# A change to a kernel

A Trainium2 kernel in raw Bass. Each change is traced through the code before it is run; then its result is given, and at the end why.

## The inputs

The reference program's inputs, by name, type and shape:

~~~text
x: float32 [32, 256, 512]
adj: float32 [256, 256]
L0_gnn_wq: float32 [256]
L0_gnn_wk: float32 [256]
L0_gnn_bm: float32 [256]
L1_gnn_W_lang: float32 [512, 512]
L1_gnn_W_grav: float32 [512, 512]
L1_gnn_W_V: float32 [512, 512]
L1_gnn_W_O: float32 [512, 512]
L1_gnn_gate_logit: float32 []
L1_gnn_log_sigma: float32 []
L2_gnn_bias: float32 [512]
L3_gnn_W_lang: float32 [512, 512]
L3_gnn_W_grav: float32 [512, 512]
L3_gnn_W_V: float32 [512, 512]
L3_gnn_W_O: float32 [512, 512]
L3_gnn_gate_logit: float32 []
L3_gnn_log_sigma: float32 []
~~~

## The kernel

This version passes the check below. Parts that the changes do not touch are left out, as marked.

~~~python
from contextlib import ExitStack
import concourse.bass as bass
from concourse import mybir
from concourse.alu_op_type import AluOpType as ALU
F32 = mybir.dt.float32
F32R = mybir.dt.float32r
# ... lines 7 to 17 stand in the diff
    NT = nodes // P
    FT = feats // P
    TURNS = batches // 2
    x_tiles = x.rearrange("b (t p) n -> p (b t) n", p=P)
    out_tiles = out.rearrange("b (t p) n -> p (b t) n", p=P)
    ctx = ExitStack()
    with ctx:
        def sbuf(name, shape, dtype=F32):
            return ctx.enter_context(nc.sbuf_tensor(name, shape, dtype))
        def sem(name):
            return ctx.enter_context(nc.semaphore(name))
        def sems(name):
            return [sem(f"{name}{s}") for s in range(2)]
        ident = sbuf("ident", [P, P])
        ones = sbuf("ones", [P, 1])
        adj_rhs_hi = sbuf("adj_rhs_hi", [P, NT, nodes + 2], F32R)
        adj_rhs_lo = sbuf("adj_rhs_lo", [P, NT, nodes + 2], F32R)
        adj_off = sbuf("adj_off", [P, NT, nodes])
        w2_hi = sbuf("w2_hi", [P, NT, nodes], F32R)
        w2_lo = sbuf("w2_lo", [P, NT, nodes], F32R)
        bm_col = sbuf("bm_col", [P, NT])
        bias2_row = sbuf("bias2_row", [P, U])
# ... lines 40 to 46 stand in the diff
        w_lo = [{k: sbuf(f"w{l}{k}_lo", [P, FT, U], F32R) for k in names} for l in range(2)]
        full = [sbuf(f"full{s}", [P, 8, U]) for s in range(2)]
        X = [f[:, 0:2, :] for f in full]
        CUR = [f[:, 2:4, :] for f in full]
        M = [f[:, 4:8, :] for f in full]
        XS = [sbuf(f"xs{s}", [P, 4, U], F32R) for s in range(2)]
        ZS = [sbuf(f"zs{s}", [P, 8, U], F32R) for s in range(2)]
        VS = [sbuf(f"vs{s}", [P, 4, U], F32R) for s in range(2)]
        qk = [sbuf(f"qk{s}", [P, FT, 2]) for s in range(2)]
        qmax_col = [sbuf(f"qmax_col{s}", [P, 1]) for s in range(2)]
        qmax = [sbuf(f"qmax{s}", [P, 1]) for s in range(2)]
        dq = [sbuf(f"dq{s}", [P, FT]) for s in range(2)]
        a_col = [sbuf(f"a_col{s}", [P, FT]) for s in range(2)]
        b_col = [sbuf(f"b_col{s}", [P, FT]) for s in range(2)]
        rsum = [sbuf(f"rsum{s}", [P, FT]) for s in range(2)]
# ... lines 62 to 64 left out
        veps = [sbuf(f"veps{s}", [P, NT]) for s in range(2)]
        rstd = [sbuf(f"rstd{s}", [P, NT]) for s in range(2)]
        diag = [sbuf(f"diag{s}", [P, 2, NT]) for s in range(2)]
        sq_l = [sbuf(f"sq_l{s}", [P, NT]) for s in range(2)]
        rnq = [sbuf(f"rnq{s}", [P, 2, NT]) for s in range(2)]
        gbias = [sbuf(f"gbias{s}", [P, NT]) for s in range(2)]
# ... lines 71 to 77 stand in the diff
        def cut(t, a, b, width):
# ... lines 79 to 91 stand in the diff
        KTL = [cut(t, 1, 2, nodes) for t in ZS]
        def plain(ap):
            return ap.bitcast(F32)
        def halves(row):
            return row.rearrange("p (t m) -> p t m", m=nodes)
        def squares(row):
            return row.rearrange("p (t m) -> p t m", m=P)
        x_loaded = sems("x_loaded")
        xh_ready = sems("xh_ready")
        xl_ready = sems("xl_ready")
        yt_done = sems("yt_done")
        yth_ready = sems("yth_ready")
        ytl_ready = sems("ytl_ready")
        kmat_ready = sems("kmat_ready")
        kb_done = sems("kb_done")
        dq_ready = sems("dq_ready")
        rows_ready = sems("rows_ready")
        cols_exp = sems("cols_exp")
        rows_exp = sems("rows_exp")
        btmp_ready = sems("btmp_ready")
        att_ready = sems("att_ready")
        ath_ready = sems("ath_ready")
        atl_ready = sems("atl_ready")
        att_sum = sems("att_sum")
        s_done = sems("s_done")
        agg_done = sems("agg_done")
        smat_ready = sems("smat_ready")
        rb_done = sems("rb_done")
        rrow_ready = sems("rrow_ready")
        scaled_ready = sems("scaled_ready")
# ... lines 122 to 127 stand in the diff
        ht_done = sems("ht_done")
        hth_ready = sems("hth_ready")
        htl_ready = sems("htl_ready")
        z_done = sems("z_done")
        zh_ready = sems("zh_ready")
# ... lines 133 to 136 left out
        vl_ready = sems("vl_ready")
        sq_ready = sems("sq_ready")
        rn_ready = sems("rn_ready")
        mat_ready = sems("mat_ready")
        bc_done = sems("bc_done")
# ... lines 142 to 149 stand in the diff
        ktl_ready = sems("ktl_ready")
        kv_done = sems("kv_done")
        x2h_ready = sems("x2h_ready")
        x2l_ready = sems("x2l_ready")
        l2_done = sems("l2_done")
# ... lines 155 to 175 left out
        adj_nat = half[3][:, 0, :].rearrange("p (t m) -> p t m", m=nodes)
        adj_rhs = full[1][:, 5:7, 0:nodes + 2]
        w2_full = half[3][:, 3, :].rearrange("p (t m) -> p t m", m=nodes)
# ... lines 179 to 181 left out
        def _(sp):
            sp.dma_start(adj_nat, adj.rearrange("(t p) m -> p t m", p=P)).then_inc(adj_loaded, 16)
            for c in range(NT):
                sp.dma_start(adj_rhs[:, c, nodes:nodes + 1],
                             wq[c * P:(c + 1) * P].unsqueeze(1)).then_inc(adj_loaded, 16)
                sp.dma_start(adj_rhs[:, c, nodes + 1:nodes + 2],
# ... lines 188 to 193 left out
            for l, (g, sg) in enumerate(((gate1, sigma1), (gate3, sigma3))):
# ... lines 195 to 205 left out
            def store(s, j):
                sp.wait_ge(cur_ready[s], j * 8 + 8)
                sp.dma_start(out_tiles[:, bass.ds((j * 2 + s) * NT, NT), :], CUR[s]).then_inc(stored[s], 16)
# ... lines 209 to 211 left out
            with sp.Fori(0, TURNS - 1) as i:
                for s in range(2):
                    sp.wait_ge(res_ready[s], i * 8 + 2)
# ... lines 215 to 222 left out
        def _(pe):
            mm = nc.tensor.matmul
            def product(dst, terms, late=1, wait=None):
                early = [(a[0], a[2]) for a in terms] + [(a[1], a[2]) if late else (a[0], a[3]) for a in terms]
                last = [(a[0], a[3]) if late else (a[1], a[2]) for a in terms]
                for n, (a, b) in enumerate(early):
                    mm(dst, a, b, start=(n == 0), stop=False)
                if wait:
                    pe.wait_ge(*wait)
                for n, (a, b) in enumerate(last):
                    ins = mm(dst, a, b, start=False, stop=(n == len(last) - 1))
                return ins
            def flip(dst, src):
                return mm(dst, src, ident[:], is_transpose=True, start=True, stop=True)
            pe.wait_ge(ident_ready, 1)
            pe.wait_ge(adj_loaded, 16 * 5)
            for c in range(NT):
                for o in range(NT):
                    last = flip(psum[1][:, 3, c * nodes + o * P:c * nodes + (o + 1) * P],
                                adj_nat[:, o, c * P:(c + 1) * P])
            last.then_inc(adj_t_done, 1)
            for q, (kind, l, src) in enumerate(jobs):
# ... lines 245 to 252 left out
                for t in range(FT):
                    dst = psum[q % 2][:, t, :]
                    for e in range(FT):
                        if kind == "vo":
                            last = mm(dst, src[:, e, t * P:(t + 1) * P], o_transposed[l][:, e, :],
                                      start=(e == 0), stop=(e == FT - 1))
                        else:
                            last = flip(dst[:, e * P:(e + 1) * P], src[:, e, t * P:(t + 1) * P])
# ... lines 261 to 288 stand in the diff
            def softmax_sums(s, j):
                pe.wait_ge(att_sum[s], j * 3 + 3)
                for t in range(FT):
                    last = mm(psum[s][:, 2, t:t + 1], ATT[s][3][:, t * P:(t + 1) * P], ones[:],
                              start=True, stop=True)
                last.then_inc(s_done[s], 1)
            def sum_rows(s, j):
                pe.wait_ge(smat_ready[s], j + 1)
                for t in range(FT):
                    last = flip(psum[s][:, 1, t * P:(t + 1) * P], squares(M[s][:, 3, :])[:, t, :])
                last.then_inc(rb_done[s], 1)
            def transpose_x(s, j, l):
                for n in range(NT):
                    pe.wait_ge(cur_ready[s], j * 8 + (4 * l + n + 1))
                    for d in range(FT):
                        c = (d % 2) * nodes + n * P
                        last = flip(psum[s][:, 1 + d // 2, c:c + P], CUR[s][:, n, d * P:(d + 1) * P])
                        if n == NT - 1 and d % 2:
                            last.then_inc(ht_done[s], 1)
            def project(s, j, l, kind, e):
                if kind == 0 and e == 0:
                    pe.wait_ge(hth_ready[s], j * 4 + (2 * l + 2))
                bank = (3, 0, 1, 2)[2 * kind + e // 2]
                wh, wl = w_hi[l]["lg"[kind]], w_lo[l]["lg"[kind]]
                cols = slice(e * P, (e + 1) * P)
                last = product(psum[s][:, bank, (e % 2) * nodes:(e % 2 + 1) * nodes],
                               [(wh[:, d, cols], wl[:, d, cols], HTH[s][:, d, :], HTL[s][:, d, :])
                                for d in range(FT)],
                               wait=(htl_ready[s], j * 4 + (2 * l + 2)) if kind == 0 and e == 0 else None)
                if e % 2:
                    last.then_inc(z_done[s], 1)
            def gram(s, j, l, kind, n):
# ... lines 321 to 325 left out
                hi = [(zh[:, e, cols], zh[:, e, :]) for e in range(FT)]
                lo = [p for e in range(FT) for p in ((zh[:, e, cols], zl[:, e, :]), (zl[:, e, cols], zh[:, e, :]))]
                for i, (a, b) in enumerate(hi + lo):
                    if n == 0 and i == len(hi):
                        pe.wait_ge(zl_ready[s], j * 8 + (4 * l + 2 * kind + 2))
                    last = mm(psum[s][:, (3, 1)[kind], n * nodes:(n + 1) * nodes], a, b,
                              start=(i == 0), stop=(i == 3 * FT - 1))
                if n == NT - 1:
                    last.then_inc(gram_done[s], 1)
            def values(s, j, l, n):
                cols = slice(n * P, (n + 1) * P)
                wh, wl = w_hi[l]["vo"], w_lo[l]["vo"]
                product(psum[s][:, 2 * n, :],
                        [(HTH[s][:, d, cols], HTL[s][:, d, cols], wh[:, d, :], wl[:, d, :])
                         for d in range(FT)]).then_inc(v_done[s], 1)
            def norm_rows(s, j, l):
                pe.wait_ge(mat_ready[s], j * 2 + (l + 1))
                pe.wait_ge(vl_ready[s], j * 4 + (2 * l + 1))
# ... lines 344 to 351 stand in the diff
                                    halves(M[s][:, 0, :])[:, n, m * P:(m + 1) * P])
                last.then_inc(kt_done[s], 1)
            def mix_values(s, j, l):
                pe.wait_ge(kth_ready[s], j * 2 + (l + 1))
                pe.wait_ge(vl_ready[s], j * 4 + (2 * l + 2))
                for n in range(NT):
                    cols = slice(n * P, (n + 1) * P)
                    product(psum[s][:, n, :],
                            [(KTH[s][:, m, cols], KTL[s][:, m, cols], VH[s][:, m, :], VL[s][:, m, :])
                             for m in range(NT)],
                            late=0, wait=(ktl_ready[s], j * 2 + (l + 1)) if n == 0 else None).then_inc(kv_done[s], 1)
            def layer2(s, j):
                pe.wait_ge(x2h_ready[s], j * 2 + 2)
                for m in range(NT):
                    cols = slice(m * P, (m + 1) * P)
                    product(psum[s][:, 2 + m, :],
                            [(w2_hi[:, n, cols], w2_lo[:, n, cols], XH[s][:, n, :], XL[s][:, n, :])
                             for n in range(NT)],
                            wait=(x2l_ready[s], j * 2 + 2) if m == 0 else None).then_inc(l2_done[s], 1)
# ... lines 371 to 377 stand in the diff
            def middle_slot(s, js, l, r, jr):
                norm_rows(r, jr, 0)
                for e in range(FT):
                    project(s, js, l, 0, e)
                transpose_k(r, jr, 0)
                project(s, js, l, 1, 0)
                mix_values(r, jr, 0)
                for e in range(1, FT):
                    project(s, js, l, 1, e)
# ... lines 387 to 389 left out
                gram(s, js, l, 1, 0)
                gram(s, js, l, 1, 1)
                values(s, js, l, 0)
                transpose_x(r, jr, 1)
                values(s, js, l, 1)
# ... lines 395 to 419 stand in the diff
                    sum_rows(r, jn)
                values(s, js, l, 0)
                values(s, js, l, 1)
                if jn is not None:
                    transpose_x(r, jn, 0)
            def tail(r, j):
                norm_rows(r, j, 1)
                transpose_k(r, j, 1)
                mix_values(r, j, 1)
# ... lines 429 to 441 left out
        def _(act):
            def run(dst, src, func=ACT.Copy, **kw):
                return nc.scalar.activation(dst, src, func, **kw)
            act.wait_ge(small_loaded, 16 * 7)
            for l in range(2):
                run(gate_tmp[:, l, 0:1], gate_in[:, l, 0:1], ACT.Exp, scale=-1.0).then_inc(gate_exp, 1)
                run(inv_s2[l][:], gate_in[:, l, 1:2], ACT.Exp, scale=-2.0).then_inc(gate_exp, 1)
            for q, (kind, l, _) in enumerate(jobs):
                if kind == "o":
                    continue
                for t in range(FT):
                    act.wait_ge(prep_pe, 4 * q + t + 1)
                    run(w_hi[l][kind][:, t, :], psum[q % 2][:, t, :]).then_inc(prep_hi, 1)
            def split_x(s, j):
                act.wait_ge(x_loaded[s], j * 16 + 16)
# ... lines 457 to 483 stand in the diff
            def relu_rows(s, j):
                for o in range(NT):
                    act.wait_ge(scaled_ready[s], j * 2 + (o + 1))
                    run(M[s][:, 1 + o, :], M[s][:, 1 + o, :], ACT.Relu,
                        bias=bm_col[:, o:o + 1]).then_inc(relu_ready[s], 1)
            def split_xt(s, j, l):
                for h in range(2):
                    act.wait_ge(ht_done[s], j * 4 + (2 * l + h + 1))
                    run(XH[s][:, h, :], psum[s][:, 1 + h, :]).then_inc(hth_ready[s], 1)
            def split_z(s, j, l, kind, part):
                act.wait_ge(z_done[s], j * 8 + (4 * l + 2 * kind + part + 1))
                run(ZS[s][:, 4 * kind + part, :],
                    psum[s][:, (3, 0, 1, 2)[2 * kind + part], :]).then_inc(zh_ready[s], 1)
            def split_v(s, j, l, n):
                act.wait_ge(v_done[s], j * 4 + (2 * l + n + 1))
                run(VH[s][:, n, :], psum[s][:, 2 * n, :]).then_inc(vh_ready[s], 1)
            def sq_row(s, j, l):
                act.wait_ge(bc_done[s], j * 2 + (l + 1))
                run(M[s][:, 3, 0:nodes], psum[s][:, 0, nodes:2 * nodes]).then_inc(sqrow_ready[s], 1)
            def gauss(s, j, l):
                act.wait_ge(dist_ready[s], j * 2 + (l + 1))
                m = halves(M[s][:, 1, :])
# ... lines 506 to 517 stand in the diff
            def split_x2(s, j):
# ... lines 519 to 538 stand in the diff
            def middle_slot(s, js, l, r, jr):
# ... lines 540 to 546 stand in the diff
                split_x2(r, jr)
                split_z(s, js, l, 1, 1)
                split_v(s, js, l, 0)
# ... lines 550 to 574 stand in the diff
                split_v(s, js, l, 1)
                if jn is not None:
                    split_xt(r, jn, 0)
# ... lines 578 to 584 stand in the diff
            with act.Fori(0, TURNS - 1) as i:
                middle_slot(1, i, 0, 0, i)
                middle_slot(0, i, 1, 1, i)
                seam_slot(1, i, 1, 0, i, i + 1)
                seam_slot(0, i + 1, 0, 1, i, i + 1)
# ... lines 590 to 595 left out
        def _(dve):
            tt = nc.vector.tensor_tensor
            ts = nc.vector.tensor_scalar
            stt = nc.vector.scalar_tensor_tensor
            links = [0, 0]
            def own(s, j, ins):
                links[s] += 1
                ins.then_inc(dve_link[s], 1)
                dve.wait_ge(dve_link[s], j * DVE_LINKS + links[s])
            def low(dst, src, hi):
                return tt(dst, src, plain(hi), ALU.subtract)
            prep = [0]
            def link(ins):
                prep[0] += 1
                ins.then_inc(prep_link, 1)
                dve.wait_ge(prep_link, prep[0])
# ... lines 612 to 616 left out
            nc.vector.tensor_copy(adj_rhs[:, :, 0:nodes],
                                  psum[1][:, 3, :].rearrange("p (t m) -> p t m", m=nodes))
            nc.vector.tensor_copy(adj_off[:], adj_nat)
            link(tt(w2_full, adj_nat, adj_nat, ALU.mult))
            for t in range(NT):
                blk = slice(t * P, (t + 1) * P)
                tt(w2_full[:, t, blk], w2_full[:, t, blk], ident[:], ALU.add)
                link(tt(scratch[t], adj_nat[:, t, blk], ident[:], ALU.mult))
                link(tt(adj_off[:, t, blk], adj_nat[:, t, blk], scratch[t], ALU.subtract))
            nc.vector.tensor_copy(adj_rhs_hi[:], adj_rhs)
            link(nc.vector.tensor_copy(w2_hi[:], w2_full))
            low(adj_rhs_lo[:], adj_rhs, adj_rhs_hi[:])
            low(w2_lo[:], w2_full, w2_hi[:]).then_inc(adj_prep, 1)
# ... lines 630 to 639 stand in the diff
                    src = psum[q % 2][:, t, :]
                    if kind == "o":
                        dve.wait_ge(prep_pe, 4 * q + t + 1)
                        nc.vector.tensor_copy(o_transposed[l][:, t, :], src).then_inc(prep_out, 1)
                    else:
                        hi += 1
                        dve.wait_ge(prep_hi, hi)
                        low(w_lo[l][kind][:, t, :], src, w_hi[l][kind][:, t, :]).then_inc(prep_out, 1)
            def norm_stats(s, j, layer):
                for n in range(NT):
                    dve.wait_ge(res_ready[s], j * 8 + (2 * layer + n + 1))
                    ins = nc.vector.bn_stats(stats[s][:, n, :], CUR[s][:, n, :])
                ins.then_inc(stats_ready[s], 1)
                dve.wait_ge(stats_ready[s], j * 4 + (layer + 1))
# ... lines 654 to 660 stand in the diff
                for n in range(NT):
                    ins = ts(CUR[s][:, n, :], CUR[s][:, n, :], mv[s][:, n, 0:1], rstd[s][:, n:n + 1],
# ... lines 663 to 670 stand in the diff
                nc.vector.tensor_copy(squares(M[s][:, 2, :]), qk[s][:, :, 1:2].to_broadcast([P, FT, P]))
                nc.vector.tensor_copy(M[s][:, 3, 0:P],
                                      qmax_col[s][:].to_broadcast([P, P])).then_inc(kmat_ready[s], 1)
            def softmax_args(s, j):
# ... lines 675 to 694 stand in the diff
                nc.vector.tensor_copy(squares(M[s][:, 3, :]),
                                      rsum[s][:].unsqueeze(2).to_broadcast([P, FT, P])).then_inc(smat_ready[s], 1)
            def scale_agg(s, j):
                dve.wait_ge(rrow_ready[s], j + 1)
                for o, bank in enumerate((3, 0)):
                    dve.wait_ge(agg_done[s], j * 2 + (o + 1))
                    tt(M[s][:, 1 + o, :], psum[s][:, bank, :], M[s][:, 0, :],
                       ALU.mult).then_inc(scaled_ready[s], 1)
            def add_x(s, j):
                for o in range(NT):
                    dve.wait_ge(relu_ready[s], j * 2 + (o + 1))
                    ins = tt(CUR[s][:, o, :], M[s][:, 1 + o, :], X[s][:, o, :], ALU.add)
                    ins.then_inc(res_ready[s], 1)
            def split_xt(s, j, l):
                for h in range(2):
                    dve.wait_ge(hth_ready[s], j * 4 + (2 * l + h + 1))
                    low(XL[s][:, h, :], psum[s][:, 1 + h, :], XH[s][:, h, :]).then_inc(htl_ready[s], 1)
            def split_z(s, j, l, kind, part):
                dve.wait_ge(zh_ready[s], j * 8 + (4 * l + 2 * kind + part + 1))
                low(ZS[s][:, 4 * kind + 2 + part, :], psum[s][:, (3, 0, 1, 2)[2 * kind + part], :],
                    ZS[s][:, 4 * kind + part, :]).then_inc(zl_ready[s], 1)
            def split_v(s, j, l, n):
                dve.wait_ge(vh_ready[s], j * 4 + (2 * l + n + 1))
                low(VL[s][:, n, :], psum[s][:, 2 * n, :], VH[s][:, n, :]).then_inc(vl_ready[s], 1)
            def cosine_start(s, j, l):
                dve.wait_ge(gram_done[s], j * 4 + (2 * l + 1))
                for n in range(NT):
                    nc.vector.tensor_tensor_reduce(
                        squares(M[s][:, 2, :])[:, n, :], psum[s][:, 3, n * (nodes + P):n * (nodes + P) + P], ident[:],
                        1.0, 0.0, ALU.mult, ALU.add, diag[s][:, 0, n:n + 1])
                own(s, j, stt(halves(M[s][:, 0, :]), halves(psum[s][:, 3, :]), 0.0, adj_off[:],
                              ALU.max, ALU.mult))
                ts(sq_l[s][:], diag[s][:, 0, :], EPS_KERNEL ** 2, None, ALU.max)
            def gauss_start(s, j, l):
                dve.wait_ge(gram_done[s], j * 4 + (2 * l + 2))
                for n in range(NT):
                    ins = nc.vector.tensor_tensor_reduce(
                        squares(M[s][:, 2, :])[:, 2 + n, :], psum[s][:, 1, n * (nodes + P):n * (nodes + P) + P], ident[:],
                        1.0, 0.0, ALU.mult, ALU.add, diag[s][:, 1, n:n + 1])
                own(s, j, ins)
                own(s, j, ts(rnq[s][:, 1, :], diag[s][:, 1, :], -0.5, None, ALU.mult))
                ts(gbias[s][:], rnq[s][:, 1, :], inv_s2[l][:], None, ALU.mult).then_inc(sq_ready[s], 1)
            def norm_squares(s, j, l):
                dve.wait_ge(rn_ready[s], j * 2 + (l + 1))
                nc.vector.tensor_copy(
                    squares(M[s][:, 2, :]),
                    rnq[s][:].rearrange("p a b -> p (a b)").unsqueeze(2).to_broadcast([P, 4, P])
                ).then_inc(mat_ready[s], 1)
            def kernel_rows(s, j, l):
                dve.wait_ge(sqrow_ready[s], j * 2 + (l + 1))
                tt(halves(M[s][:, 1, :]), halves(psum[s][:, 1, :]),
                   M[s][:, 3:4, 0:nodes].to_broadcast([P, NT, nodes]), ALU.add).then_inc(dist_ready[s], 1)
                m = halves(M[s][:, 0, :])
                for n in range(NT):
# ... lines 749 to 770 stand in the diff
                low(ZS[s][:, 1, :], psum[s][:, 3, :], ZS[s][:, 0, :]).then_inc(ktl_ready[s], 1)
# ... lines 772 to 778 stand in the diff
                    low(XL[s][:, n, :], CUR[s][:, n, :], XH[s][:, n, :]).then_inc(x2l_ready[s], 1)
            def add_bias2(s, j):
                for m in range(NT):
                    dve.wait_ge(l2_done[s], j * 2 + (m + 1))
                    tt(CUR[s][:, m, :], psum[s][:, 2 + m, :], bias2_row[:], ALU.add).then_inc(res_ready[s], 1)
# ... lines 784 to 790 stand in the diff
                norm_stats(s, j, 0)
                normalise(s, j, 0)
# ... lines 793 to 799 stand in the diff
                split_kt(r, jr, 0)
                add_kv(r, jr, 0)
                norm_stats(r, jr, 1)
                split_z(s, js, l, 1, 0)
                normalise(r, jr, 1)
# ... lines 805 to 810 left out
                gauss_start(s, js, l)
                split_v(s, js, l, 0)
                norm_squares(s, js, l)
                split_xt(r, jr, 1)
                split_v(s, js, l, 1)
# ... lines 816 to 841 stand in the diff
                    scale_agg(r, jn)
                    add_x(r, jn)
                    norm_stats(r, jn, 0)
                gauss_start(s, js, l)
                split_v(s, js, l, 0)
                if jn is not None:
                    normalise(r, jn, 0)
                norm_squares(s, js, l)
# ... lines 850 to 861 stand in the diff
                norm_stats(r, j, 3)
                normalise(r, j, 3)
            first_layer(0, 0)
            seam_slot(0, 0, 0, 1, None, 0)
            with dve.Fori(0, TURNS - 1) as i:
# ... lines 867 to 876 left out
        def _(pool):
# ... lines 878 to 881 left out
            def split_x(s, j):
                pool.wait_ge(xh_ready[s], j + 1)
                nc.gpsimd.tensor_tensor(XL[s], X[s], plain(XH[s]), ALU.subtract).then_inc(xl_ready[s], 1)
            def add_att(s, j):
                for t in range(1, FT):
                    pool.wait_ge(atl_ready[s], j * 4 + (t + 1))
                    if t > 1:
                        pool.wait_ge(att_sum[s], j * 3 + (t - 1))
                    nc.gpsimd.tensor_tensor(ATT[s][t], ATT[s][t - 1], ATT[s][t], ALU.add).then_inc(att_sum[s], 1)
            def inverse_std(s, j, layer):
                pool.wait_ge(var_ready[s], j * 4 + (layer + 1))
# ... lines 893 to 901 left out
            def seam_slot(s, js, l, r, jr, jn):
                if jn is not None:
                    split_x(r, jn)
                if jr is not None:
                    inverse_std(r, jr, 3)
                if jn is not None:
# ... lines 908 to 910 left out
            split_x(0, 0)
# ... lines 912 to 929 left out
def kernel(**inputs):
# ... lines 931 to 942 left out
    for i, (shape, dtype) in enumerate(_OUTS):
# ... lines 944 to 948 left out
~~~

## The check

Each version is built for the chip and then run in the instruction-level simulator with its race detector on. The run must end, and the outputs must be finite and agree with the reference within bounds. A version can fail by a data race, a semaphore race, a deadlock, NaN or inf, wrong values, a read of memory that it has not written, or a refusal by the build. The simulator fills memory that was never written with NaN and refuses most reads of bytes that still belong to an earlier tile. The race detector takes semaphore waits and drains, with what follows from them, as order. Queue order serves between TensorE's matmuls and transposes, except in the row-tile case below; on another engine it does not order a compute instruction's write after an earlier compute instruction's read, whatever the distance. It also counts as data races, when nothing orders them, two engines on one PSUM bank and 32-partition quadrant, reads included; two matmuls from different row tiles of one tiling mode into one bank and quadrant; and two Pool instructions in which different Q7 cores both read or both write the same 16 partitions, the cores being counted from each operand's start partition. A wait on an engine's compute instruction covers its earlier compute instructions. Most reads of SBUF or PSUM bytes last written under another tensor's name are refused, padding included.

## Change 1, to the kernel above

~~~diff
--- before.py
+++ after.py
@@ -7,11 +7,12 @@
 ACT = mybir.ActivationFunctionType
 AX = mybir.AxisListType
 P = 128
+TILE_ORDER = (2, 0, 1, 3)
 U = 512
 EPS_LN = 1e-5
 EPS_KERNEL = 1e-8
 SLOPE = 0.01
-DVE_LINKS = 22
+DVE_LINKS = 20
 def gnn_stack(nc, x, adj, wq, wk, bm, w1l, w1g, w1v, w1o, gate1, sigma1, bias2,
               w3l, w3g, w3v, w3o, gate3, sigma3, out):
     batches, nodes, feats = x.shape
@@ -40,7 +41,7 @@
         minus_half = sbuf("minus_half", [P, NT])
         gate_in = sbuf("gate_in", [P, 2, 2])
         gate_tmp = sbuf("gate_tmp", [P, 2, 2])
-        mix = [sbuf(f"mix{l}", [P, 2, NT]) for l in range(2)]
+        mix = [sbuf(f"mix{l}", [P, 2]) for l in range(2)]
         inv_s2 = [sbuf(f"inv_s2{l}", [P, 1]) for l in range(2)]
         names = ("l", "g", "vo")
         w_hi = [{k: sbuf(f"w{l}{k}_hi", [P, FT, U], F32R) for k in names} for l in range(2)]
@@ -71,7 +72,7 @@
         deg = [sbuf(f"deg{s}", [P, 2, NT]) for s in range(2)]
         degm = [sbuf(f"degm{s}", [P, 2, NT]) for s in range(2)]
         rdeg = [sbuf(f"rdeg{s}", [P, 2, NT]) for s in range(2)]
-        coef = [sbuf(f"coef{s}", [P, 2, NT]) for s in range(2)]
+        coef = [sbuf(f"coef{s}", [P, NT]) for s in range(2)]
         psum = [ctx.enter_context(nc.psum_tensor(f"psum{s}", [P, 4, U], F32)) for s in range(2)]
         XH = [t[:, 0:2, :] for t in XS]
         XL = [t[:, 2:4, :] for t in XS]
@@ -79,13 +80,13 @@
             return t[:, a:b, :].rearrange("p a (c w) -> p (a c) w", w=width)
         HTH = [cut(t, 0, 2, nodes) for t in XS]
         HTL = [cut(t, 2, 4, nodes) for t in XS]
-        YTH = [cut(t, 0, 2, nodes) for t in VS]
-        YTL = [cut(t, 2, 4, nodes) for t in VS]
+        YTH = [cut(t, 2, 4, nodes) for t in ZS]
+        YTL = [cut(t, 4, 6, nodes) for t in ZS]
         VH = [t[:, 0:2, :] for t in VS]
         VL = [t[:, 2:4, :] for t in VS]
         ATT = [[f[:, u, :] for u in (6, 7, 2, 3)] for f in full]
-        ATH = [t[:, 0:4, :] for t in ZS]
-        ATL = [t[:, 4:8, :] for t in ZS]
+        ATH = [[t[:, u, :] for u in range(4)] for t in VS]
+        ATL = [[t[:, u, :] for u in (0, 1, 6, 7)] for t in ZS]
         ZH = [[cut(t, 4 * k, 4 * k + 2, nodes) for k in range(2)] for t in ZS]
         ZL = [[cut(t, 4 * k + 2, 4 * k + 4, nodes) for k in range(2)] for t in ZS]
         KTH = [cut(t, 0, 1, nodes) for t in ZS]
@@ -122,6 +123,7 @@
         relu_ready = sems("relu_ready")
         res_ready = sems("res_ready")
         stats_ready = sems("stats_ready")
+        mean_ready = sems("mean_ready")
         var_ready = sems("var_ready")
         rstd_ready = sems("rstd_ready")
         cur_ready = sems("cur_ready")
@@ -142,8 +144,6 @@
         sqrow_ready = sems("sqrow_ready")
         dist_ready = sems("dist_ready")
         gauss_ready = sems("gauss_ready")
-        coef_ready = sems("coef_ready")
-        ag_ready = sems("ag_ready")
         k_ready = sems("k_ready")
         kt_done = sems("kt_done")
         kth_ready = sems("kth_ready")
@@ -261,28 +261,30 @@
                     last.then_inc(prep_pe, 1)
             def adj_x(s, j):
                 pe.wait_ge(xh_ready[s], j + 1)
-                pe.wait_ge(res_ready[s], j * 8)
-                for t in range(FT):
+                pe.wait_ge(k_ready[s], j * 2)
+                for t in TILE_ORDER:
                     cols = slice(t * P, (t + 1) * P)
                     product(psum[s][:, t, 0:nodes + 2],
                             [(XH[s][:, c, cols], XL[s][:, c, cols], adj_rhs_hi[:, c, :], adj_rhs_lo[:, c, :])
                              for c in range(NT)],
-                            late=0, wait=(xl_ready[s], j + 1) if t == 0 else None).then_inc(yt_done[s], 1)
+                            late=0, wait=(xl_ready[s], j + 1) if t == TILE_ORDER[0] else None).then_inc(yt_done[s], 1)
             def k_rows(s, j):
                 pe.wait_ge(kmat_ready[s], j + 1)
                 for t in range(FT):
-                    flip(psum[s][:, 0, t * P:(t + 1) * P], squares(M[s][:, 2, :])[:, t, :])
+                    flip(psum[s][:, 2, t * P:(t + 1) * P], squares(M[s][:, 2, :])[:, t, :])
                 flip(psum[s][:, 1, 0:P], M[s][:, 3, 0:P]).then_inc(kb_done[s], 1)
-            def aggregate(s, j):
-                for t in range(FT):
+            def aggregate(s, j, tiles):
+                if 0 in tiles:
+                    pe.wait_ge(res_ready[s], j * 8)
+                for t in tiles:
                     pe.wait_ge(ath_ready[s], j * 4 + (t + 1))
                     for o, bank in enumerate((3, 0)):
                         for y in (YTH, YTL):
-                            mm(psum[s][:, bank, :], y[s][:, t, o * P:(o + 1) * P], ATH[s][:, t, :],
+                            mm(psum[s][:, bank, :], y[s][:, t, o * P:(o + 1) * P], ATH[s][t],
                                start=(t == 0 and y is YTH), stop=False)
                     pe.wait_ge(atl_ready[s], j * 4 + (t + 1))
                     for o, bank in enumerate((3, 0)):
-                        last = mm(psum[s][:, bank, :], YTH[s][:, t, o * P:(o + 1) * P], ATL[s][:, t, :],
+                        last = mm(psum[s][:, bank, :], YTH[s][:, t, o * P:(o + 1) * P], ATL[s][t],
                                   start=False, stop=(t == FT - 1))
                         if t == FT - 1:
                             last.then_inc(agg_done[s], 1)
@@ -344,8 +346,10 @@
                 for t in range(4):
                     last = flip(psum[s][:, 0, t * P:(t + 1) * P], squares(M[s][:, 2, :])[:, t, :])
                 last.then_inc(bc_done[s], 1)
-            def transpose_k(s, j, l):
+            def transpose_k(s, j, l, lo_next=None):
                 pe.wait_ge(k_ready[s], j * 2 + (l + 1))
+                if l == 1 and lo_next is not None:
+                    pe.wait_ge(kmat_ready[s], lo_next + 1)
                 for m in range(NT):
                     for n in range(NT):
                         last = flip(psum[s][:, 3, m * nodes + n * P:m * nodes + (n + 1) * P],
@@ -371,7 +375,7 @@
             def first_layer(s, j):
                 adj_x(s, j)
                 k_rows(s, j)
-                aggregate(s, j)
+                aggregate(s, j, (0, 1, 2, 3))
                 softmax_sums(s, j)
                 sum_rows(s, j)
                 transpose_x(s, j, 0)
@@ -395,25 +399,29 @@
             def seam_slot(s, js, l, r, jr, jn):
                 if jr is not None:
                     norm_rows(r, jr, 1)
-                for e in range(FT):
+                for e in range(3):
                     project(s, js, l, 0, e)
-                if jr is not None:
-                    transpose_k(r, jr, 1)
+                if jn is not None:
+                    adj_x(r, jn)
+                project(s, js, l, 0, 3)
+                if jr is not None:
+                    transpose_k(r, jr, 1, jn)
+                if jn is not None:
+                    k_rows(r, jn)
                 project(s, js, l, 1, 0)
                 if jr is not None:
                     mix_values(r, jr, 1)
-                if jn is not None:
-                    adj_x(r, jn)
                 project(s, js, l, 1, 1)
+                if jn is not None:
+                    aggregate(r, jn, (0, 1))
                 project(s, js, l, 1, 2)
-                if jn is not None:
-                    k_rows(r, jn)
                 project(s, js, l, 1, 3)
                 gram(s, js, l, 0, 0)
                 gram(s, js, l, 0, 1)
+                if jn is not None:
+                    aggregate(r, jn, (2, 3))
                 gram(s, js, l, 1, 0)
                 if jn is not None:
-                    aggregate(r, jn)
                     softmax_sums(r, jn)
                 gram(s, js, l, 1, 1)
                 if jn is not None:
@@ -457,27 +465,29 @@
                 act.wait_ge(v_done[s], j * 4)
                 run(XH[s], X[s]).then_inc(xh_ready[s], 1)
             def split_adj_x(s, j):
-                act.wait_ge(kv_done[s], j * 4)
-                for t in range(FT):
-                    act.wait_ge(yt_done[s], j * 4 + (t + 1))
+                for n, t in enumerate(TILE_ORDER):
+                    act.wait_ge(yt_done[s], j * 4 + (n + 1))
                     run(YTH[s][:, t, :], psum[s][:, t, 0:nodes]).then_inc(yth_ready[s], 1)
             def softmax_factors(s, j):
                 act.wait_ge(dq_ready[s], j + 1)
                 run(a_col[s][:], dq[s][:], ACT.Exp)
                 run(b_col[s][:], dq[s][:], ACT.Exp, scale=SLOPE).then_inc(cols_exp[s], 1)
-                act.wait_ge(rows_ready[s], j + 1)
-                run(M[s][:, 1, :], M[s][:, 1, :], ACT.Exp, scale=SLOPE - 1.0)
+                act.wait_ge(rows_ready[s], j * 2 + 1)
+                run(M[s][:, 1, :], M[s][:, 1, :], ACT.Exp, scale=SLOPE - 1.0).then_inc(rows_exp[s], 1)
+                act.wait_ge(rows_ready[s], j * 2 + 2)
                 run(M[s][:, 0, :], M[s][:, 0, :], ACT.Exp, scale=1.0 - SLOPE).then_inc(rows_exp[s], 1)
             def low_slope(s, j, t):
                 if t == 0:
                     act.wait_ge(cols_exp[s], j + 1)
-                    act.wait_ge(rows_exp[s], j + 1)
+                    act.wait_ge(rows_exp[s], j * 2 + 1)
                 if t == 2:
                     act.wait_ge(stored[s], j * 16)
                 run(ATT[s][t], M[s][:, 1, :], scale=b_col[s][:, t:t + 1]).then_inc(btmp_ready[s], 1)
             def split_att(s, j, t):
+                if t == 0:
+                    act.wait_ge(kv_done[s], j * 4)
                 act.wait_ge(att_ready[s], j * 4 + (t + 1))
-                run(ATH[s][:, t, :], ATT[s][t]).then_inc(ath_ready[s], 1)
+                run(ATH[s][t], ATT[s][t]).then_inc(ath_ready[s], 1)
             def sum_row(s, j):
                 act.wait_ge(rb_done[s], j + 1)
                 run(M[s][:, 0, :], psum[s][:, 1, :]).then_inc(rrow_ready[s], 1)
@@ -506,12 +516,6 @@
                 for n in range(NT):
                     last = run(m[:, n, :], m[:, n, :], ACT.Exp, scale=inv_s2[l][:], bias=gbias[s][:, n:n + 1])
                 last.then_inc(gauss_ready[s], 1)
-            def weigh_gauss(s, j, l):
-                act.wait_ge(coef_ready[s], j * 2 + (l + 1))
-                m = halves(M[s][:, 1, :])
-                for n in range(NT):
-                    last = run(m[:, n, :], m[:, n, :], scale=coef[s][:, 1, n:n + 1])
-                last.then_inc(ag_ready[s], 1)
             def split_kt(s, j, l):
                 act.wait_ge(kt_done[s], j * 2 + (l + 1))
                 run(ZS[s][:, 0, :], psum[s][:, 3, :]).then_inc(kth_ready[s], 1)
@@ -519,20 +523,17 @@
                 for n in range(NT):
                     act.wait_ge(cur_ready[s], j * 8 + (2 + n + 1))
                     run(XH[s][:, n, :], CUR[s][:, n, :]).then_inc(x2h_ready[s], 1)
-            def attention(s, j):
-                low_slope(s, j, 0)
-                low_slope(s, j, 1)
-                split_att(s, j, 0)
-                low_slope(s, j, 2)
-                split_att(s, j, 1)
-                low_slope(s, j, 3)
-                split_att(s, j, 2)
-                split_att(s, j, 3)
+            def attention(s, j, t):
+                low_slope(s, j, t)
+                low_slope(s, j, t + 1)
+                split_att(s, j, t)
+                split_att(s, j, t + 1)
             def first_layer(s, j):
                 split_x(s, j)
                 split_adj_x(s, j)
                 softmax_factors(s, j)
-                attention(s, j)
+                attention(s, j, 0)
+                attention(s, j, 2)
                 sum_row(s, j)
                 relu_rows(s, j)
                 split_xt(s, j, 0)
@@ -540,7 +541,6 @@
                 sq_row(r, jr, 0)
                 gauss(r, jr, 0)
                 split_z(s, js, l, 0, 0)
-                weigh_gauss(r, jr, 0)
                 split_z(s, js, l, 0, 1)
                 split_kt(r, jr, 0)
                 split_z(s, js, l, 1, 0)
@@ -550,25 +550,24 @@
                 split_xt(r, jr, 1)
                 split_v(s, js, l, 1)
             def seam_slot(s, js, l, r, jr, jn):
+                if jn is not None:
+                    split_x(r, jn)
                 if jr is not None:
                     sq_row(r, jr, 1)
                     gauss(r, jr, 1)
                 split_z(s, js, l, 0, 0)
-                if jr is not None:
-                    weigh_gauss(r, jr, 1)
-                if jn is not None:
-                    split_x(r, jn)
+                if jn is not None:
+                    split_adj_x(r, jn)
                 split_z(s, js, l, 0, 1)
                 if jr is not None:
                     split_kt(r, jr, 1)
                 if jn is not None:
-                    split_adj_x(r, jn)
+                    softmax_factors(r, jn)
+                    attention(r, jn, 0)
                 split_z(s, js, l, 1, 0)
-                if jn is not None:
-                    softmax_factors(r, jn)
                 split_z(s, js, l, 1, 1)
                 if jn is not None:
-                    attention(r, jn)
+                    attention(r, jn, 2)
                     sum_row(r, jn)
                     relu_rows(r, jn)
                 split_v(s, js, l, 0)
@@ -578,7 +577,6 @@
             def tail(r, j):
                 sq_row(r, j, 1)
                 gauss(r, j, 1)
-                weigh_gauss(r, j, 1)
                 split_kt(r, j, 1)
             first_layer(0, 0)
             seam_slot(0, 0, 0, 1, None, 0)
@@ -630,10 +628,8 @@
             dve.wait_ge(gate_exp, 4)
             for l in range(2):
                 link(ts(gate_tmp[:, l, 1:2], gate_tmp[:, l, 0:1], 1.0, None, ALU.add))
-                link(nc.vector.reciprocal(mix[l][:, 0, 0:1], gate_tmp[:, l, 1:2]))
-                nc.vector.tensor_copy(mix[l][:, 0, 1:2], mix[l][:, 0, 0:1])
-                for n in range(NT):
-                    link(ts(mix[l][:, 1, n:n + 1], mix[l][:, 0, 0:1], -1.0, 1.0, ALU.mult, ALU.add))
+                link(nc.vector.reciprocal(mix[l][:, 0:1], gate_tmp[:, l, 1:2]))
+                link(ts(mix[l][:, 1:2], mix[l][:, 0:1], -1.0, 1.0, ALU.mult, ALU.add))
             hi = 0
             for q, (kind, l, _) in enumerate(jobs):
                 for t in range(FT):
@@ -654,7 +650,8 @@
                 nc.vector.tensor_copy(count[s][:], stats[s][:, 0, 0:1])
                 for n in range(NT):
                     ins = nc.vector.bn_aggr(mv[s][:, n, :], stats[s][:, n, :])
-                own(s, j, ins)
+                ins.then_inc(mean_ready[s], 1)
+                dve.wait_ge(mean_ready[s], j * 4 + (layer + 1))
                 ts(veps[s][:], mv[s][:, :, 1], EPS_LN, None, ALU.add).then_inc(var_ready[s], 1)
             def normalise(s, j, layer):
                 dve.wait_ge(rstd_ready[s], j * 4 + (layer + 1))
@@ -663,8 +660,8 @@
                              ALU.subtract, ALU.mult)
                     ins.then_inc(cur_ready[s], 1)
             def split_adj_x(s, j):
-                for t in range(FT):
-                    dve.wait_ge(yth_ready[s], j * 4 + (t + 1))
+                for n, t in enumerate(TILE_ORDER):
+                    dve.wait_ge(yth_ready[s], j * 4 + (n + 1))
                     low(YTL[s][:, t, :], psum[s][:, t, 0:nodes], YTH[s][:, t, :]).then_inc(ytl_ready[s], 1)
                 own(s, j, nc.vector.tensor_copy(qk[s][:], psum[s][:, :, nodes:nodes + 2]))
                 own(s, j, nc.vector.reduce_max(qmax_col[s][:], qk[s][:, :, 0], AX.X))
@@ -675,20 +672,18 @@
                 dve.wait_ge(kb_done[s], j + 1)
                 own(s, j, nc.vector.reduce_max(qmax[s][:], psum[s][:, 1, 0:P], AX.X))
                 ts(dq[s][:], qk[s][:, :, 0], qmax[s][:], None, ALU.subtract).then_inc(dq_ready[s], 1)
-                ts(M[s][:, 1, :], psum[s][:, 0, :], qmax[s][:], 0.0, ALU.add, ALU.max)
-                ts(M[s][:, 0, :], psum[s][:, 0, :], qmax[s][:], 0.0, ALU.add,
+                ts(M[s][:, 1, :], psum[s][:, 2, :], qmax[s][:], 0.0, ALU.add,
+                   ALU.max).then_inc(rows_ready[s], 1)
+                ts(M[s][:, 0, :], psum[s][:, 2, :], qmax[s][:], 0.0, ALU.add,
                    ALU.min).then_inc(rows_ready[s], 1)
-            def attention(s, j):
-                for t in range(FT):
-                    dve.wait_ge(btmp_ready[s], j * 4 + (t + 1))
-                    stt(ATT[s][t], M[s][:, 0, :], a_col[s][:, t:t + 1], ATT[s][t],
-                        ALU.mult, ALU.max).then_inc(att_ready[s], 1)
-                    if t:
-                        split_att(s, j, t - 1)
-                split_att(s, j, FT - 1)
+            def attention(s, j, t):
+                dve.wait_ge(rows_exp[s], j * 2 + 2)
+                dve.wait_ge(btmp_ready[s], j * 4 + (t + 1))
+                stt(ATT[s][t], M[s][:, 0, :], a_col[s][:, t:t + 1], ATT[s][t],
+                    ALU.mult, ALU.max).then_inc(att_ready[s], 1)
             def split_att(s, j, t):
                 dve.wait_ge(ath_ready[s], j * 4 + (t + 1))
-                low(ATL[s][:, t, :], ATT[s][t], ATH[s][:, t, :]).then_inc(atl_ready[s], 1)
+                low(ATL[s][t], ATT[s][t], ATH[s][t]).then_inc(atl_ready[s], 1)
             def sum_squares(s, j):
                 dve.wait_ge(s_done[s], j + 1)
                 own(s, j, nc.vector.reciprocal(rsum[s][:], psum[s][:, 2, 0:FT]))
@@ -749,22 +744,20 @@
                     ins = stt(m[:, n, :], psum[s][:, 0, 0:nodes], rnq[s][:, 0, n:n + 1], m[:, n, :],
                               ALU.mult, ALU.mult, accum_out=deg[s][:, 0, n:n + 1])
                 own(s, j, ins)
-            def kernel_weights(s, j, l):
+            def kernel_mix(s, j, l):
                 dve.wait_ge(gauss_ready[s], j * 2 + (l + 1))
-                g = halves(M[s][:, 1, :])
+                m, g = halves(M[s][:, 0, :]), halves(M[s][:, 1, :])
                 for n in range(NT):
                     ins = stt(g[:, n, :], g[:, n, :], 1.0, adj_off[:, n, :], ALU.min, ALU.mult,
                               accum_out=deg[s][:, 1, n:n + 1])
                 own(s, j, ins)
-                own(s, j, ts(degm[s][:], deg[s][:], EPS_KERNEL, None, ALU.max))
+                ts(degm[s][:], deg[s][:], EPS_KERNEL, None, ALU.max)
+                own(s, j, ts(g, g, mix[l][:, 1:2], None, ALU.mult))
                 own(s, j, nc.vector.reciprocal(rdeg[s][:], degm[s][:]))
-                tt(coef[s][:], rdeg[s][:], mix[l][:], ALU.mult).then_inc(coef_ready[s], 1)
-            def kernel_mix(s, j, l):
-                dve.wait_ge(coef_ready[s], j * 2 + (l + 1))
-                dve.wait_ge(ag_ready[s], j * 2 + (l + 1))
-                m, g = halves(M[s][:, 0, :]), halves(M[s][:, 1, :])
-                for n in range(NT):
-                    ins = stt(m[:, n, :], m[:, n, :], coef[s][:, 0, n:n + 1], g[:, n, :], ALU.mult, ALU.add)
+                own(s, j, stt(coef[s][:], rdeg[s][:, 0, :], mix[l][:, 0:1], degm[s][:, 1, :],
+                              ALU.mult, ALU.mult))
+                for n in range(NT):
+                    ins = stt(m[:, n, :], m[:, n, :], coef[s][:, n:n + 1], g[:, n, :], ALU.mult, ALU.add)
                 ins.then_inc(k_ready[s], 1)
             def split_kt(s, j, l):
                 dve.wait_ge(kth_ready[s], j * 2 + (l + 1))
@@ -772,7 +765,8 @@
             def add_kv(s, j, l):
                 for n in range(NT):
                     dve.wait_ge(kv_done[s], j * 4 + (2 * l + n + 1))
-                    tt(CUR[s][:, n, :], psum[s][:, n, :], CUR[s][:, n, :], ALU.add).then_inc(res_ready[s], 1)
+                    stt(CUR[s][:, n, :], psum[s][:, n, :], rdeg[s][:, 1, n:n + 1], CUR[s][:, n, :],
+                        ALU.mult, ALU.add).then_inc(res_ready[s], 1)
             def split_x2(s, j):
                 for n in range(NT):
                     dve.wait_ge(x2h_ready[s], j * 2 + (n + 1))
@@ -784,7 +778,9 @@
             def first_layer(s, j):
                 split_adj_x(s, j)
                 softmax_args(s, j)
-                attention(s, j)
+                for t in range(FT):
+                    attention(s, j, t)
+                    split_att(s, j, t)
                 sum_squares(s, j)
                 scale_agg(s, j)
                 add_x(s, j)
@@ -793,7 +789,6 @@
                 split_xt(s, j, 0)
             def middle_slot(s, js, l, r, jr):
                 kernel_rows(r, jr, 0)
-                kernel_weights(r, jr, 0)
                 split_z(s, js, l, 0, 0)
                 kernel_mix(r, jr, 0)
                 split_z(s, js, l, 0, 1)
@@ -816,26 +811,36 @@
             def seam_slot(s, js, l, r, jr, jn):
                 if jr is not None:
                     kernel_rows(r, jr, 1)
-                    kernel_weights(r, jr, 1)
                 split_z(s, js, l, 0, 0)
                 if jr is not None:
                     kernel_mix(r, jr, 1)
+                if jn is not None:
+                    end_batch_links(r)
+                    split_adj_x(r, jn)
                 split_z(s, js, l, 0, 1)
                 if jr is not None:
                     split_kt(r, jr, 1)
+                if jn is not None:
+                    softmax_args(r, jn)
+                    attention(r, jn, 0)
+                    attention(r, jn, 1)
+                if jr is not None:
                     add_kv(r, jr, 1)
+                if jn is not None:
+                    split_att(r, jn, 0)
+                if jr is not None:
                     norm_stats(r, jr, 3)
-                    end_batch(r, jr)
-                if jn is not None:
-                    split_adj_x(r, jn)
+                if jn is not None:
+                    split_att(r, jn, 1)
                 if jr is not None:
                     normalise(r, jr, 3)
                 split_z(s, js, l, 1, 0)
-                if jn is not None:
-                    softmax_args(r, jn)
                 split_z(s, js, l, 1, 1)
                 if jn is not None:
-                    attention(r, jn)
+                    attention(r, jn, 2)
+                    attention(r, jn, 3)
+                    split_att(r, jn, 2)
+                    split_att(r, jn, 3)
                 cosine_start(s, js, l)
                 if jn is not None:
                     sum_squares(r, jn)
@@ -850,12 +855,11 @@
                 split_v(s, js, l, 1)
                 if jn is not None:
                     split_xt(r, jn, 0)
-            def end_batch(s, j):
+            def end_batch_links(s):
                 assert links[s] in (0, DVE_LINKS), links
                 links[s] = 0
             def tail(r, j):
                 kernel_rows(r, j, 1)
-                kernel_weights(r, j, 1)
                 kernel_mix(r, j, 1)
                 split_kt(r, j, 1)
                 add_kv(r, j, 1)
~~~

### Trace

1. The hunks in order.
 - Constants: `TILE_ORDER` is new, and `DVE_LINKS` goes from 22 to 20.
 - Buffers: `mix` becomes [P,2] and `coef` [P,NT].
 - Views: `YTH`/`YTL` move to ZS slots 2:4 and 4:6, `ATH` to VS 0..3, `ATL` to ZS 0,1,6,7.
 - Semaphores: `mean_ready` is added; `coef_ready` and `ag_ready` go.
 - PE: `adj_x` waits `k_ready` and uses tile order 2,0,1,3. `k_rows` writes bank 2 instead of 0. `aggregate` takes tile lists. `transpose_k` gains a `kmat_ready` wait. In the seam, `adj_x` and `k_rows` move ahead of `mix_values`.
 - ACT: the `kv_done` wait moves to `split_att`; `rows_ready`/`rows_exp` count two per batch; `weigh_gauss` goes; the seam is reordered.
 - DVE: new `kernel_mix`, `add_kv` scaled by `rdeg`, attention per tile, links reset earlier, seam reordered.

2. Is the links count right? Each of four `norm_stats` loses one `own`: minus 4. Per layer, `kernel_weights` had three (`ins`, `degm`, `rdeg`); `kernel_mix` has four (`ins`, `g`, `rdeg`, `coef`): plus 2 over two layers. 22 - 4 + 2 = 20. The reset after `kernel_mix(r, jr, 1)` misses nothing, since `add_kv`, `norm_stats` and `normalise` of layer 3 contain no `own` in the printed lines, and `mean_ready` replaces it with 4 counts a batch.

3. Is the new arithmetic the same? `coef` is rdeg0 · mix0 · degm1, and g is scaled by mix1. `add_kv` multiplies by rdeg1, giving mix0/deg0 and mix1/deg1. `degm` is ordered before the reciprocal, because `own(... ts(g, g, ...))` is issued after it and its wait covers it. `mix[l][:, 0:1]` is written by the linked reciprocal. Values agree.

4. Are the moved views safe? With two node tiles and four feature tiles, KTH and KTL are ZS slots 0 and 1, and V occupies VS 0..3.
 ACT's `split_att` for t=0 waits `kv_done[s], j * 4`, so the last `mix_values` has finished reading K and V before ATH[0] is written. DVE writes ATL[0] only after `ath_ready` j*4+1, which follows that wait.
 YTH and YTL cover ZS 2..5, last read by the previous slot's `gram` on stream r. `yt_done` comes from PE after those matmuls, and the Trainium skill's TensorE page says matmuls start and complete in program order. This closes.

5. Is M[0] overwritten while PE transposes it? `softmax_args` waits `kb_done`, raised by `k_rows`, which PE issues after `transpose_k(r, jr, 1, jn)`. M[2] and M[3] are rewritten after `kernel_rows` used the result of `norm_rows`. ATT[2] and ATT[3] lie on CUR, and `low_slope` t=2 waits `stored`. No conflict.

6. Does `adj_x` overwrite live banks? `pe.wait_ge(k_ready[s], j * 2)` is met after the old batch's second `kernel_mix`, hence after DVE's reads of banks 0 and 1, and ACT's `sq_row` and `gauss` lie before it in the chain. Bank 3 is then reused by `transpose_k`, whose `kmat_ready` wait follows ACT's and DVE's reads of all four yt tiles. Does that wait deadlock? DVE reaches `kmat_ready` after `kernel_mix` and `split_adj_x`; those need `adj_x`, which PE issued earlier. No cycle appears.

7. The same question for the banks of `k_rows` and `mix_values`. PE's order in a seam with both jr and jn, such as `seam_slot(1, i, 1, 0, i, i + 1)` at i=0 (r=0, jr=0, jn=1), is: `transpose_k(0,0,1,1)`, `k_rows(0,1)`, `project(1,..,1,0)`, `mix_values(0,0,1)`.
 `k_rows` writes bank 2 and `flip(psum[s][:, 1, 0:P], M[s][:, 3, 0:P]).then_inc(kb_done[s], 1)`, making `kb_done[0]` 2. `mix_values` writes `psum[s][:, n, :]`: bank 0 for n=0, then bank 1 for n=1, all 128 partitions and 512 columns.
 DVE reads bank 1 in `softmax_args`: `reduce_max(qmax[s][:], psum[s][:, 1, 0:P], AX.X)`, after `kb_done[0]` >= 2.

8. Which wait puts the n=1 product after that read? `mix_values` waits `kth_ready[0]` >= 2, `vl_ready[0]` >= 4 and, for n=0 only, `ktl_ready[0]` >= 2.
 - `kth_ready` is raised by ACT's `split_kt(r, jr, 1)`, before `softmax_factors` waits `dq_ready`; it carries nothing from `softmax_args`.
 - `vl_ready` comes from the previous slot.
 - `ktl_ready` is raised by DVE's `split_kt(r, jr, 1)`, which stands immediately before `softmax_args(r, jn)` in the DVE seam. A wait on it covers earlier DVE instructions, not the later `reduce_max`.

9. Could a neighbour supply the order? Between `k_rows` and `mix_values`, PE runs only `project(s, js, l, 1, 0)`. Its one wait, `hth_ready`, applies for `kind == 0 and e == 0`, so kind 1 waits for nothing. n=1 of `mix_values` has `wait=None`. The first PE wait that follows `softmax_args` is `ath_ready` in `aggregate(r, jn, (0, 1))`, after both products. The read and the write are therefore unordered, on the same bytes as well as the same bank and quadrants. The skill's PSUM page says such accesses by two engines at once are a collision that hardware neither arbitrates nor stalls. In the old order `k_rows` followed `mix_values`.

10. Remaining places. Bank 2 read by `softmax_args` is next written by `softmax_sums`, after `att_sum`, which follows the attention. `aggregate` takes banks 3 and 0 behind `res_ready` j*8, so after `add_kv` and `split_kt`. `rows_ready` and `rows_exp` thresholds match two increments a batch. ACT's early `split_x` has `v_done` j*4 before rewriting XH.

11. Forecast: the fault met first is the unordered pair on psum[r] bank 1, DVE's `reduce_max` of the k maximum against PE's second `mix_values` product. It needs no rare schedule for a detector based on waits, and arises in the first seam that carries both jr and jn. Actual timing may well leave the values intact, since the n=0 matmuls intervene, so the expected report is a data race rather than wrong numbers.

Verdict before the run: it fails with a data race (chance of passing: 4 in 100).

### Result

The version failed with a data race.

~~~text
PsumBankConflict: PSUM bank conflict (core 0): PE WRITE(psum0) and the earlier DVE READ(psum0) both use PSUM bank 1, partitions 0-31, and nothing orders them: the earlier instruction is DVE instruction #277 and engine PE is only synchronized with DVE instructions through #276.
Prior Instruction I-3493 : DVE TensorReduce wait:S[kb_done0]>=R[DVE_tmp_3490] out=[dt.float32@qmax0_set:[[1, 128], [1, 1]]] in=[dt.float32@psum0_set+512:[[2048, 128], [1, 128]]] op=AluOpType.max axis=AxisListType.X  update:S[dve_link0]++1
Current Instruction I-1255 :  PE Matmult out=[dt.float32@psum0_set+512:[[2048, 128], [1, 512]]] in=[dt.float32r@vs0_set:[[2048, 128], [1, 512]], dt.float32r@zs0_set+128:[[4096, 128], [1, 128]]] start_tensor_calc=True stop_tensor_calc=False tile_size=(128, 128) tile_position=(0, 0) 
~~~

## Trying a fix

Steps 8 and 9 found it: DVE #277 is the `reduce_max` behind `kb_done0`, on bank 1; PE is synchronized through #276, which matches `ktl_ready`. The n=1 product of `mix_values` needs a later DVE count; `dq_ready` supplies it and keeps the new order.

~~~diff
--- before.py
+++ after.py
@@ -356,8 +356,10 @@
                                     halves(M[s][:, 0, :])[:, n, m * P:(m + 1) * P])
                 last.then_inc(kt_done[s], 1)
-            def mix_values(s, j, l):
+            def mix_values(s, j, l, jn=None):
                 pe.wait_ge(kth_ready[s], j * 2 + (l + 1))
                 pe.wait_ge(vl_ready[s], j * 4 + (2 * l + 2))
                 for n in range(NT):
+                    if n == 1 and jn is not None:
+                        pe.wait_ge(dq_ready[s], jn + 1)
                     cols = slice(n * P, (n + 1) * P)
                     product(psum[s][:, n, :],
@@ -411,5 +413,5 @@
                 project(s, js, l, 1, 0)
                 if jr is not None:
-                    mix_values(r, jr, 1)
+                    mix_values(r, jr, 1, jn)
                 project(s, js, l, 1, 1)
                 if jn is not None:
~~~

`dq_ready` is raised once a batch by the DVE instruction after `reduce_max`, so `jn + 1` covers the bank 1 read. That instruction needs `kb_done`, which PE raises before `mix_values`, so no cycle arises. Bank 0 is already covered by the `kmat_ready` wait, and bank 2 is untouched here. The remaining risk is another fault of the reordered seam that this report hid, above all in left-out lines; the printed chains appear closed. Chance of passing: 86 in 100.

The patched version passed the check.

The pass confirms that the n=1 product had to come after DVE's read of the maxima, though the patched version was not run on a chip. The patch cures the fault: PE now waits for a count that DVE raises just after that read. It gives up the overlap of the n=1 product, and of the PE instructions queued behind it, with `reduce_max` and the `ts` that follows; n=0 does not wait for that read. The wait could also stand before the loop over `n`, holding back both products.

## Why change 1 failed

The deciding rule comes from the check: two engines on one PSUM bank and quadrant need an order, and here the bytes overlap too. Before the change `k_rows` followed `mix_values`, and the next writer of bank 1, `sum_rows`, waited for `smat_ready`. A chip is exposed as well: the Trainium skill's PSUM page says the hardware neither arbitrates nor stalls such a collision, and readers mostly get wrong data.

The trace in hindsight. The forecast was right, and by the true cause. Steps 7 and 8 decided it, and both hold.

Step 6 says of `kernel_mix` and `split_adj_x` that "those need `adj_x`"; only `split_adj_x` does, and `adj_x` itself waits for `kernel_mix`. There is still no cycle.

Step 9 has two false statements. The wait on `hth_ready` is not the "one wait" of `project`: it also passes `htl_ready` to `product`, under the same condition, so kind 1 still waits for nothing. The other is "The first PE wait that follows `softmax_args` is `ath_ready`". `aggregate(r, jn, (0, 1))` contains tile 0, so it first waits `res_ready[s], j * 8`, which is 8 for jn=1. That count comes from `add_kv`, which stands after `softmax_args` on DVE. `add_kv` itself waits for `kv_done` from both products, so the wait comes too late and the finding holds.

Step 11 misnames the value that is read. It speaks of "the k maximum", but `qmax_col` is the `reduce_max` over `qk[s][:, :, 0]`, the `wq` column; the instructions and the bank that it names are right.

The pass of the patched version also supports, under the check, the answers given in steps 2 to 6 and 10, the count of 20 links among them.

To carry over. When a producer into a PSUM bank is moved ahead of another writer of that bank on the same engine, check that the later writer waits for the other engine's read of the first result. A wait on that reader's immediately preceding instruction does not cover it.
